# A change to a kernel

A Trainium2 kernel in Tile. Each change is traced through the code before it is run; then its result is given, and at the end why.

## The inputs

From the reference program:

~~~python
kernel_name = 'mk_gnn_resnorm_d1_gnn_r8_b42399'
_drawn_inputs = setup_inputs
def setup_inputs(seed: int=0):
    np.random.seed(seed)
    _w = jnp.asarray
    def _rec_inputs():
        import jax
        import jax.numpy as jnp
        _gk = jax.random.key(seed)
        x = -0.000202 + 1 * jax.random.normal(jax.random.fold_in(_gk, 1), (12500, 128), jnp.float32)
        _s = jax.random.randint(jax.random.fold_in(_gk, 2), (200000,), 0, 12500, jnp.int32)
        _d = jax.random.randint(jax.random.fold_in(_gk, 3), (200000,), 0, 12500, jnp.int32)
        _loop = jnp.arange(12500, dtype=jnp.int32)
        src = jnp.concatenate([_s, _d, _loop])
        dst = jnp.concatenate([_d, _s, _loop])
        _o = jnp.argsort(dst, stable=True)
        src = src[_o]
        dst = dst[_o]
        return (x, src, dst)
    x, src, dst = _rec_inputs()
    def _L0_gnn_setup():
        import jax, jax.numpy as jnp
        import numpy as np
        N_NODES = 6250
        N_EDGES = 100000
        IN_FEAT = 128
        OUT_FEAT = 128
        key = jax.random.key(seed)
        ks = jax.random.split(key, 9)
        s = 1.0 / np.sqrt(IN_FEAT)
        return {'x': jax.random.normal(ks[0], (N_NODES, IN_FEAT), dtype=jnp.float32), 'src': jax.random.randint(ks[1], (N_EDGES,), 0, N_NODES), 'dst': jax.random.randint(ks[2], (N_EDGES,), 0, N_NODES), 'W1': jax.random.uniform(ks[3], (IN_FEAT, OUT_FEAT), jnp.float32, -s, s), 'b1': jax.random.uniform(ks[4], (OUT_FEAT,), jnp.float32, -s, s), 'W2': jax.random.uniform(ks[5], (OUT_FEAT, 1), jnp.float32, -s, s), 'b2': jax.random.uniform(ks[6], (1,), jnp.float32, -s, s), 'W4': jax.random.uniform(ks[7], (IN_FEAT, OUT_FEAT), jnp.float32, -s, s), 'b4': jax.random.uniform(ks[8], (OUT_FEAT,), jnp.float32, -s, s)}
    _L0_gnn_all = _L0_gnn_setup()
    _L0_gnn_in = {k: v for k, v in _L0_gnn_all.items() if k in ('W1', 'b1', 'W2', 'b2', 'W4', 'b4')}
    del _L0_gnn_all
    return {'x': x, 'src': src, 'dst': dst, 'L0_gnn_W1': _L0_gnn_in['W1'], 'L0_gnn_b1': _L0_gnn_in['b1'], 'L0_gnn_W2': _L0_gnn_in['W2'], 'L0_gnn_b2': _L0_gnn_in['b2'], 'L0_gnn_W4': _L0_gnn_in['W4'], 'L0_gnn_b4': _L0_gnn_in['b4']}
def setup_inputs(seed=0):
    import zlib
    import numpy as np
    out = dict(_drawn_inputs(seed))
    spreads = {}
    factors = {'L0_gnn_b1': 26.638}
    for name, (base, spread) in spreads.items():
        noise = np.random.default_rng([zlib.crc32(name.encode()), seed]).standard_normal(out[name].shape)
        drawn = base * np.exp(spread * noise) if base else spread * noise
        out[name] = jnp.asarray(drawn.astype(out[name].dtype))
    for name, factor in factors.items():
        out[name] = (out[name] * factor).astype(out[name].dtype)
    return out
~~~

## The kernel

This version passes the check below. Parts that the changes do not touch are left out, as marked.

~~~python
from contextlib import ExitStack, contextmanager
import concourse.bass as bass
import concourse.tile as tile
from concourse import mybir
from concourse.bass import IndirectOffsetOnAxis, ds
from concourse.masks import make_identity
# ... lines 7 to 12 stand in the diff
OP = mybir.AluOpType
AX = mybir.AxisListType
SP = mybir.EngineType.SP
P = 128
D = 128
K = 8
BE = K * P
SUB = 2
WB = 96
SW = 41
AW = 130
G = 4
TC = 8
TG = 7
NZ = 9
AHEAD = 4
# ... lines 29 to 40 stand in the diff
EPS = 1e-5
@with_exitstack
def gnn_resnorm(
    ctx: ExitStack,
# ... lines 45 to 55 left out
):
    nc = tc.nc
    N = x.shape[0]
    E = src.shape[0]
    E1 = PLAIN * BE
    NS = PLAIN - (E1 - E) // CE
    NF = PLAIN + (E - E1) // CE
# ... lines 63 to 73 left out
    const = ctx.enter_context(tc.tile_pool(name="const", bufs=1))
    dram = ctx.enter_context(tc.tile_pool(name="dram", bufs=1, space=bass.MemoryType.DRAM))
    z = dram.tile([N, 2 * D], F32, name="z")
    ep = ctx.enter_context(tc.tile_pool(name="edges", bufs=1))
    pp = ctx.enter_context(tc.tile_pool(name="placed", bufs=2))
    sets = [(s0, min(P, NS - s0), min(P, NF - s0)) for s0 in range(PLAIN, NS, P)]
# ... lines 80 to 82 left out
    def set_of(s):
        s0 = 0 if s < PLAIN else PLAIN + (s - PLAIN) // P * P
# ... lines 85 to 90 left out
    def load(i):
        s0, n, full = sets[i]
        es = ep.tile([P, CE], I32, name="es")
# ... lines 94 to 122 left out
    ident = const.tile([P, P], F32, name="ident")
# ... lines 124 to 129 left out
    b4_r, b1_r, w2_r = rows["b4_r"], rows["b1_r"], rows["w2_r"]
    b2_c = const.tile([P, 1], F32, name="b2_c")
    nc.sync.dma_start(b2_c, bass.AP(tensor=b2.tensor, offset=b2.offset, ap=[[0, P], [1, 1]]))
    nc.sync.dma_start(wts[:, 1, :], W4)
    src_g = load_first(src, FIRST, MORE)
    dst_g = load_first(dst, FIRST, MORE)
# ... lines 136 to 138 left out
                   allow_small_or_imprecise_dtypes=True)
    iota_p = const.tile([P, 1], F32, name="iota_p")
    nc.gpsimd.iota(iota_p, pattern=[[0, 1]], base=0, channel_multiplier=1,
                   allow_small_or_imprecise_dtypes=True)
# ... lines 143 to 149 stand in the diff
    nc.vector.memset(ones_r, 1.0)
    cps = ctx.enter_context(tc.tile_pool(name="ps_c", bufs=1, space=bass.MemoryType.PSUM))
    fix = cps.tile([P, 512], F32, name="fix")
# ... lines 153 to 168 stand in the diff
            nc.vector.tensor_scalar(c, iota_p, float(n), v, op0=OP.is_ge, op1=OP.mult)
            return c
        ge = [at_least(f"ge{i}", i * SW) for i in range(4)]
# ... lines 172 to 177 left out
        nc.vector.memset(to, 1.0)
        place_c = const.tile([P, 1], F32, name="place_c")
        nc.vector.tensor_add(place_c, ge[1], ge[2])
        nc.vector.tensor_scalar(place_c, place_c, -float(SW), None, op0=OP.mult)
# ... lines 182 to 210 left out
        at = behind[WB:, 3 * SW:3 * SW + 3]
        nc.vector.tensor_scalar(at, lag[WB:, 3 * SW:3 * SW + 3], float(WB - 3 * SW), 4.25,
                                op0=OP.is_equal, op1=OP.mult)
        nc.vector.tensor_scalar(at, at, -4.0, None, op0=OP.add)
        place_w = const.tile([P, 1], F32, name="place_w")
        nc.vector.tensor_scalar(place_w, iota_p, -float(P), None, op0=OP.add)
        node_c = const.tile([P, 1], F32, name="node_c")
        nc.vector.tensor_scalar(node_c, iota_p, float(HT), None, op0=OP.mult)
        nc.vector.tensor_scalar(nid, iota_row[:, :HT], node_c, None, op0=OP.add)
        pair = const.tile([P, P // SUB], BF16, name="pair")
        nc.vector.tensor_add(pair, ident[:, 0::2], ident[:, 1::2])
        turn = []
        for h in range(SUB):
# ... lines 224 to 241 stand in the diff
    def tiles(s):
        return K if s < NF else KT
    def rows_of(s):
        if s < NH:
            t = zbuf[s // 2].rearrange("p k d -> p (k d)")[:, (s % 2) * BE:(s % 2 + 1) * BE]
# ... lines 247 to 250 left out
    def gather(s):
        (src_i, _, _), i = set_of(s)
        for k in range(tiles(s)):
# ... lines 254 to 257 left out
            at = (s * K + k) * 4 * len(chunks) // (NH * K) - 6
            if s < NH and 0 <= at < len(table_steps):
                waits.append((table_steps[at], mybir.DependencyClass.Sync))
# ... lines 261 to 264 left out
            gathers.append(ins)
    base_b = const.tile([1, NK], I32, name="base_b")
    base_f = const.tile([1, NS], F32, name="base_f")
    first_c = const.tile([P, NS], F32, name="first_c")
    base_c = const.tile([P, NK, SUB], F32, name="base_c")
    base_cs = base_c.rearrange("p b h -> p (b h)")
# ... lines 271 to 277 stand in the diff
        nc.vector.tensor_scalar(base_b[:, b0:b1_], base_r[:, c0:c1:SUB], float(N - WB), None,
                                op0=OP.min)
        nc.vector.tensor_copy(base_f[:, c0:c1], base_r[:, c0:c1])
        pb = ps.tile([P, G, P], F32, name="pw").rearrange("p g d -> p (g d)")[:, :c1 - c0]
        nc.tensor.matmul(pb, ones_r, base_f[:, c0:c1], start=True, stop=True)
        first = first_c[:, c0:c1]
        nc.vector.tensor_copy(first, pb)
        for h in range(SUB):
            nc.vector.tensor_scalar(base_c[:, b0:b1_, h], first[:, ::SUB],
                                    float(N - WB), None, op0=OP.min)
        nc.vector.tensor_scalar(first, first, float(N - SW), None, op0=OP.min)
        nc.vector.tensor_sub(far[:, c0:c1], first, base_cs[:, c0:c1])
        nc.vector.memset(far[WB:, c0:c1], 0.25)
# ... lines 291 to 311 left out
    def first_turned(t, ps):
# ... lines 313 to 315 left out
        pt = ps.tile([P, G, P], F32, name="pw")[:, 0, :n]
# ... lines 317 to 320 left out
    def place_first_dst(s0, m, ps, t):
        pt = first_turned(t, ps)
        def spread_k(t):
            t = t[:, s0:s0 + m].rearrange("p (o s) -> p o s", o=1)
            return t.to_broadcast([P, K, m])
        o = const.tile([P, K, FIRST], F32, name="f_o")[:, :, :m]
        nc.vector.tensor_tensor(o, pt, spread_k(first_c), op=OP.subtract)
        r = const.tile([P, K, FIRST], F32, name="f_r")[:, :, :m]
        nc.vector.tensor_tensor(r, pt, spread_k(base_cs), op=OP.subtract)
        for j, t in ((1, r), (2, o)):
            nc.scalar.activation(placed[0][j][:, :, s0:s0 + m], t, AF.Copy)
        check(r, WB)
        check(o, SW)
# ... lines 334 to 340 stand in the diff
        v.tensor_scalar(c[:, 0:1], d0, -float(BIG), float(NOT * BIG), op0=OP.mult, op1=OP.add)
        v.tensor_scalar(c[:, 1:2], d0, -float(N - SW), 0.0, op0=OP.add, op1=OP.max)
        v.tensor_scalar(c[:, 1:2], c[:, 1:2], -float(NOT), None, op0=OP.add)
        v.tensor_scalar(c[:, 2:3], bb, float(N - WB), float(NOT), op0=OP.min, op1=OP.add)
# ... lines 345 to 353 stand in the diff
                               op0=OP.add, op1=OP.add)
        yield
        t = ep.tile([P, CE], F32, name="et")[:n]
        nc.scalar.activation(t, ed[:, :CE], AF.Identity, scale=float(BIG), bias=c[:, 0:1])
        C = CE // 3
        for j in range(3):
# ... lines 360 to 366 stand in the diff
            nc.scalar.activation(step, step, AF.Square, accum_out=b[:, 4 + j:5 + j])
            nc.scalar.activation(q, q, AF.Square, accum_out=b[:, 7 + j:8 + j])
            yield
        v.tensor_add(b[:, 4:5], b[:, 4:5], b[:, 5:6])
        v.tensor_add(b[:, 4:5], b[:, 4:5], b[:, 6:7])
        v.tensor_sub(b[:, 4:5], b[:, 4:5], c[:, 3:4])
        v.memset(b[:, 5:7], 0.0)
# ... lines 374 to 423 stand in the diff
            v.tensor_tensor_scan(count, out_, most[:n].to_broadcast([n, C]),
# ... lines 425 to 440 stand in the diff
                bit = bits[:n, :c2 - c0]
                v.tensor_scalar(bit, w[:, c0:c2], 7 - r, 31,
                                op0=OP.logical_shift_left, op1=OP.arith_shift_right)
                v.scalar_tensor_tensor(u[:, c0:c2], bit, -1, w[:, c0:c2],
                                       op0=OP.bitwise_xor, op1=OP.bitwise_and)
# ... lines 446 to 461 stand in the diff
        f = ep.tile([P, CE], F32, name="es")[:n]
        low = w.bitcast(U16).rearrange("p (e h) -> p e h", h=2)[:, :BE, 0]
        nc.scalar.activation(f[:, :BE], low, AF.Copy)
        yield
        for e, to in ((f, src_i), (t, rel)):
            for k0 in range(0, K, G):
                pt = ps.tile([P, G, P], F32, name="pw")
                for j in range(G):
                    nc.tensor.transpose(pt[:, j, :n], e[:, (k0 + j) * P:(k0 + j + 1) * P],
                                        ident[:n, :n])
                nc.scalar.activation(to[:, k0:k0 + G, :n], pt[:, :, :n], AF.Copy)
# ... lines 473 to 480 stand in the diff
    ) as ps_l:
        parts, blocks = {}, {}
# ... lines 483 to 488 stand in the diff
            xt = zbuf[NX + 3 + h // 2].rearrange("p k d -> p (k d)")
            xt = xt[:, h % 2 * BE:(h % 2 + 1) * BE].rearrange("p (t d) -> p t d", d=D)
            nc.scalar.dma_start(
                xt[:np_, :m, :], x[n0:n0 + np_ * m, :].rearrange("(p t) d -> p t d", t=m))
            return xt
        def table_chunk(c, xt):
            n0, np_, m = chunks[c]
            zt = zbuf[NX + c % 3]
            py = ps_h.tile([P, K, D], F32, name="ph")
            for g0 in range(0, m, G):
                g = min(G, m - g0)
                px = ps_l.tile([P, G, P], F32, name="pd" if g0 else "pw")
# ... lines 501 to 507 stand in the diff
                                          start=True, stop=True)
                table_steps.append(pe)
            dve = nc.vector.tensor_copy(zt[:np_, :m, :D], py[:np_, :m, :])
            act = nc.scalar.activation(zt[:np_, :m, D:], xt[:np_, :m, :], AF.Copy)
# ... lines 512 to 515 left out
        def after(instructions):
            with ExitStack() as stack:
                for i in instructions:
                    stack.enter_context(tc.issue_after(i.ins))
                yield
        def load_block(b):
            base = nc.values_load(base_b[0:1, b:b + 1], engines=[SP], min_val=0, max_val=N - WB,
                                  skip_runtime_bounds_check_because="base_b is at most N - WB")
            xw = wp.tile([P, D], F32, name="xw", bufs=5)
            nc.sync.dma_start(xw[:WB], x[ds(base, WB), :])
            blocks[b] = {"base": base, "xw": xw}
            if b * SUB >= PLAIN:
                (_, _, rows_d), i = set_of(b * SUB)
                to_all = wp.tile([P, SUB, BE], BF16, name="to_all")
                nc.sync.dma_start(
# ... lines 531 to 543 stand in the diff
            nc.tensor.transpose(pw[:, :WB], d["xw"][:WB], ident[:WB, :WB])
            xwT = wp.tile([P, P], F32, name="xwT")
            nc.scalar.activation(xwT[:, :WB], pw[:, :WB], AF.Copy)
            pw = ps_l.tile([P, G, P], F32, name="pw")[:, :2, :]
            nc.tensor.matmul(pw[:WB], xwT[:, :WB], wts, start=True, stop=False)
            nc.tensor.matmul(pw[:WB, 1, :], ones_b[:, :WB], b4_3, start=False, stop=True)
            yu = yu_buf[b % len(yu_buf)]
            nc.scalar.activation(yu[:WB], pw[:WB], AF.Copy)
            d.update(u=yu[:, 1, :], yb=yu[:, 0, :])
            d["y3"] = part_y(b * SUB, SUB, d["yb"])
        def part_y(s, ns, yb):
            py = ps_l.tile([P, G, P], F32, name="pw")[:, :ns, :]
            for h in range(ns):
                pick = wp.tile([P, P], F32, name="pick")
# ... lines 558 to 569 left out
        def one_hot(s, half):
# ... lines 571 to 574 left out
            if s < PLAIN:
                (_, _, off), i = set_of(s)
                pd = ps_l.tile([P, G, P], F32, name="pd")
                pd = pd.rearrange("p k e -> p (k e)").bitcast(BF16)
                pd = pd.rearrange("p (k e) -> p k e", e=P)[:, :G, :]
# ... lines 580 to 585 left out
            elif half == 0:
                n = tiles(s)
                b, h = divmod(s, SUB)
                at = blocks[b]["to_all"].rearrange("p h (k e) -> p h k e", e=P)
                gap = oh[:3 * SW, :n, :]
                nc.scalar.activation(gap, at[:3 * SW, h, :n, :], AF.Abs, bias=away[:3 * SW])
                nc.scalar.activation(gap, gap, AF.Relu, scale=-1.0, bias=1.0)
        def spread_y(s):
            d = parts[s]
            b, h = divmod(s, SUB)
            d["ph"] = ps_h.tile([P, K, D], F32, name="ph")
            for k in range(tiles(s) if s >= NH else 0):
                nc.tensor.matmul(d["ph"][:, k, :], d["oh"][:, k, :], blocks[b]["y3"][h],
                                 start=True, stop=True)
# ... lines 600 to 606 stand in the diff
        def both(s):
            d = parts[s]
            b, h = divmod(s, SUB)
            for k0 in range(0, K, G):
# ... lines 611 to 617 stand in the diff
                    nc.tensor.matmul(ph, d["oh"][:, k0 + j, :], blocks[b]["y3"][h],
                                     start=True, stop=False)
                    nc.tensor.matmul(ph, xT[:, j, :], wneg, start=False, stop=True)
        def weights(s):
            n = tiles(s)
# ... lines 623 to 629 stand in the diff
                nc.vector.scalar_tensor_tensor(
                    h, d["ph"], 0.0, w2_f.to_broadcast([P, K, D]), op0=OP.max, op1=OP.mult)
            else:
                ph = d["ph"][:, :n, :]
                nc.vector.tensor_sub(ph, ph, zs[:, :n, :D])
                nc.vector.scalar_tensor_tensor(
# ... lines 636 to 683 stand in the diff
            b, h = divmod(s, SUB)
            bd = blocks[b]
# ... lines 686 to 694 stand in the diff
                                        None, op0=OP.is_equal)
                terms.append((sh[:WB, :WB], carry[0][:WB]))
            for i, (one, w) in enumerate(terms):
                nc.tensor.matmul(pa, one, w, start=h == 0 and i == 0,
                                 stop=h == 1 and i == len(terms) - 1)
            if h:
                total(b)
        def total(b):
            d = blocks[b]
            pa = d["pa"][:WB]
            a = wp.tile([P, AW], F32, name="a")
            nc.scalar.activation(a[:WB], pa, AF.Copy)
# ... lines 707 to 711 left out
        def normalize(b):
            d = blocks.pop(b)
            nc.vector.tensor_sub(own[:WB], own[:WB], d["a"][:WB, :D])
            if not batch:
                batch.append((wp.tile([P, LB, D], F32, name="v"),
                              wp.tile([P, LB, 2], F32, name="mv"), []))
            v, mv, of = batch[0]
# ... lines 719 to 726 left out
            if len(of) == LB or left < 3:
                m = len(of)
                sd = wp.tile([P, LB], F32, name="sd")
                nc.scalar.activation(sd[:WB, :m], mv[:WB, :m, 1], AF.Sqrt, bias=eps_c[:WB])
                nc.vector.reciprocal(sd[:WB, :m], sd[:WB, :m])
                ready.extend((base, v[:WB, j, :], mv[:WB, j, 0:1], sd[:WB, j:j + 1])
                             for j, base in enumerate(of))
                batch.clear()
            for _ in range(min(1 if left >= 12 else 3, len(ready))):
                base, vb, mean, rstd = ready.pop(0)
                o = wp.tile([P, D], F32, name="o", bufs=3)
                nc.vector.tensor_scalar(o[:WB], vb, mean, rstd, op0=OP.subtract, op1=OP.mult)
                nc.sync.dma_start(out[ds(base, WB), :], o[:WB])
            assert left or not ready
        def fetch(b):
            if b < NK:
# ... lines 743 to 748 stand in the diff
            done.append(table_chunk(c, xts[c]))
        first = place_first_src(0, FIRST, ps_l, src_f)
        gathered = [0]
# ... lines 752 to 762 left out
        with after(done[1]):
            place_first_dst(0, FIRST, ps_l, dst_f)
            place_c, m12, m2, yu_buf, behind, ones_b, b4_3, hot_c = constants()
            place_w = hot_c[0]
# ... lines 767 to 775 left out
        with after(done[7]):
            bases(FIRST, NS, ps_l)
            check_bases()
            place_first_src(FIRST, MORE, ps_l, src_g)
            place_first_dst(FIRST, MORE, ps_l, dst_g)
        turns = {s0 - P + AHEAD: i for i, (s0, _, _) in enumerate(sets) if i}
        edges = {}
        with after(done[9]):
            window(0)
            for s in (0, 1):
                one_hot(s, 0)
# ... lines 787 to 804 stand in the diff
                fetch(b + 2)
                if b + 1 < NK:
                    window(b + 1)
            if s + AHEAD < NS:
                gather(s + AHEAD)
            if s >= NH and s + 2 < NS:
# ... lines 811 to 820 stand in the diff
                if s == NS - 1:
                    weighted.append(weigh(s))
            if s % SUB == 0 and b > 1:
                with after(weighted if s == NS else []):
                    normalize(b - 2)
            if s % SUB and b + 1 in hot_blocks:
# ... lines 827 to 829 left out
            if s + 2 < NS and tiles(s + 2) > G:
                one_hot(s + 2, 1)
            if s % SUB == 0 and b + 1 in hot_blocks:
# ... lines 833 to 843 stand in the diff
            normalize(NK - 1)
    bad_i = const.tile([P, 1], I32, name="bad_i")
    with tc.tile_pool(name="post_ps", bufs=1, space=bass.MemoryType.PSUM) as pps:
        one = const.tile([P, 1], F32, name="one")
        nc.vector.tensor_reduce(one, bad, AX.X, OP.max)
        pb = pps.tile([P, P], F32, name="pb2")
        nc.tensor.transpose(pb, one.to_broadcast([P, P]), ident)
        nc.vector.tensor_reduce(one, pb, AX.X, OP.max)
        nc.vector.tensor_scalar(bad_i, one, 0.0, None, op0=OP.is_gt)
    flag = nc.values_load(bad_i[0:1, 0:1], min_val=0, max_val=1)
    with tc.If(flag > 0):
        any_dst(tc, x, out, src, dst, wneg, wts, b1, W2, b2_c, b4, b4_r, ident, iota_row, iota_p, eps_c)
def any_dst(tc, x, out, src, dst, wneg, wts, b1, W2, b2_c, b4, b4_r, ident, iota_row, iota_p, eps_c):
    nc = tc.nc
    N = x.shape[0]
    E = src.shape[0]
    NT = -(-N // P)
    NF = N // P
    NR = (NT + 1) * P
    groups = [(t, min(TG, NF - t), P) for t in range(0, NF, TG)]
    if N % P:
        groups.append((NF, 1, N % P))
    with tc.tile_pool(name="g_dram", bufs=1, space=bass.MemoryType.DRAM) as dram:
        z = dram.tile([NR, 2 * D], F32, name="z")
        acc = dram.tile([NR, AW], F32, name="acc")
        with tc.tile_pool(name="g_pre", bufs=1) as ep:
# ... lines 870 to 879 left out
        with tc.tile_pool(name="g_tab", bufs=2) as tp, tc.tile_pool(
            name="g_tab_ps", bufs=2, space=bass.MemoryType.PSUM
        ) as tps:
            for t0, nt, n in groups:
                xs = tp.tile([P, TG, D], F32, name="gx")
# ... lines 885 to 890 left out
                for j in range(nt):
                    px = tps.tile([P, P], F32, name="gpx")
                    nc.tensor.transpose(px[:, :n], xs[:n, j, :], ident[:n, :n])
                    xT = tp.tile([P, P], F32, name="gxT")
# ... lines 895 to 899 left out
        with tc.tile_pool(name="gen1", bufs=1) as g1, tc.tile_pool(
            name="gen", bufs=2
        ) as gp, tc.tile_pool(name="gen_ps", bufs=2, space=bass.MemoryType.PSUM) as gps:
# ... lines 903 to 907 left out
            w2_r = g1.tile([P, D], F32, name="w2_r")
# ... lines 909 to 911 left out
            def block(e0, n_k, n_p):
# ... lines 913 to 921 left out
                for k, n in enumerate([n_p] * n_k):
# ... lines 923 to 931 left out
                    hs = gp.tile([P, D], F32, name="ghs")
                    lg = gp.tile([P, 1], F32, name="glg")
# ... lines 934 to 940 left out
                    pd = gps.tile([P, P], F32, name="gpd")
# ... lines 942 to 952 left out
                    nc.vector.scalar_tensor_tensor(
                        e[:n, :n], same[:n, :n], 1.0, lower[:n, :n], op0=OP.mult, op1=OP.mult,
                        accum_out=c[:n, 0:1])
# ... lines 956 to 958 left out
                    to = gp.tile([P, 1], I32, name="gto")
# ... lines 960 to 963 left out
            whole = E // BE * BE
# ... lines 965 to 970 left out
        with tc.tile_pool(name="g_fin", bufs=2) as fp, tc.tile_pool(
            name="g_fin_ps", bufs=2, space=bass.MemoryType.PSUM
        ) as fps:
            for t0, nt, n in groups:
                for j in range(nt):
# ... lines 976 to 978 left out
                    xs = fp.tile([P, D], F32, name="fx")
                    nc.sync.dma_start(xs[:n], x[r0:r0 + n, :])
                    px = fps.tile([P, P], F32, name="fpx")
                    nc.tensor.transpose(px[:, :n], xs[:n], ident[:n, :n])
                    xT = fp.tile([P, P], F32, name="fxT")
# ... lines 984 to 1007 left out
def kernel(**inputs):
# ... lines 1009 to 1013 left out
    for name in _INS:
        a = _np.ascontiguousarray(inputs[name])
        arrays[f"in_{name}_dram"] = a
        args.append(nc.dram_tensor(f"in_{name}_dram", a.shape, mybir.dt.from_np(a.dtype), kind="ExternalInput").ap())
    shape = tuple(inputs['x'].shape)
    args.append(nc.dram_tensor("out_0_dram", shape, F32, kind="ExternalOutput").ap())
# ... lines 1020 to 1023 left out
~~~

## The check

Each version is built for the chip and then run in the instruction-level simulator with its race detector on. The run must end, and the outputs must be finite and agree with the reference within bounds. A version can fail by a data race, a semaphore race, a deadlock, NaN or inf, wrong values, a read of memory that it has not written, or a refusal by the build. The simulator fills memory that was never written with NaN and refuses most reads of bytes that still belong to an earlier tile. Tile gives a tile its slot at its first write; tiles of one tag take their slots in the order in which the code first writes them, while other ready work may be reordered; a deadlock over slots is found when the kernel is built.

## Change 1, to the kernel above

~~~diff
--- before.py
+++ after.py
@@ -7,6 +7,7 @@
 from concourse._compat import with_exitstack
 F32 = mybir.dt.float32
 BF16 = mybir.dt.bfloat16
+F16 = mybir.dt.float16
 I32 = mybir.dt.int32
 U16 = mybir.dt.uint16
 AF = mybir.ActivationFunctionType
@@ -29,12 +30,15 @@
 LB = 6
 NH = 8
 FIRST = P // K
-MORE = 2
+MORE = 4
 PLAIN = FIRST + MORE
 HS = 64
+HR = 2
+HB = 8
+LAST = 96
 HT = 9
 HOT = P * HT
-CE = 1116
+CE = 1182
 PM = 31
 BIG = 1 << 16
 NOT = P
@@ -143,7 +147,8 @@
     lag = const.tile([P, P], F32, name="lag")
     nc.gpsimd.iota(lag, pattern=[[-1, P]], base=0, channel_multiplier=1,
                    allow_small_or_imprecise_dtypes=True)
-    wneg = const.tile([P, D], F32, name="wneg")
+    wni = const.tile([P, 2, D], F32, name="wni")
+    wneg = wni[:, 0, :]
     eps_c = const.tile([P, 1], F32, name="eps_c")
     nc.vector.memset(eps_c, EPS)
     ones_r = const.tile([1, P], F32, name="ones_r")
@@ -153,16 +158,17 @@
     iota_f = fix[:, :WB].rearrange("p (o m) -> p o m", o=1)
     own = fix[:, WB:WB + D]
     nid = fix[:, WB + D:WB + D + HT]
-    bits = fix[:, WB + D + HT:WB + D + HT + 186 + 64].bitcast(I32)
-    gate = fix[:, 512 - 3 * K:].rearrange("p (i k) -> p i k", k=K)
+    bits = fix[:, WB + D + HT:512 - 2 * K].bitcast(I32)
+    gate = fix[:, 512 - 2 * K:].rearrange("p (i k) -> p i k", k=K)
     w2_f = w2_r.rearrange("p (o m) -> p o m", o=1)
     YB = WB + 3
     oh_buf = [const.tile([P, K, P], BF16, name=f"oh{i}") for i in range(2)]
-    to = const.tile([P, P], F32, name="to")
+    to = const.tile([P, HR, P], F32, name="to")
     away = const.tile([P, 1], F32, name="away")
     def constants():
         nc.vector.tensor_copy(ident_b, ident)
         nc.vector.tensor_scalar_mul(wneg, wts[:, 0, :], -1.0)
+        nc.vector.tensor_copy(wni[:, 1, :], ident)
         nc.scalar.activation(fix[:, :WB], iota_row[:, :WB], AF.Copy)
         def at_least(name, n, v=1.0):
             c = const.tile([P, 1], F32, name=name)
@@ -224,18 +230,25 @@
             turn.append(const.tile([P, 1], F32, name=f"turn{h}"))
             nc.vector.tensor_reduce(turn[h], ident[:, h::2], AX.X, OP.add)
         most = const.tile([P, 1], F32, name="most")
-        nc.vector.memset(most, float(SW + HS))
+        nc.vector.memset(most, float(SW + HR * HS))
         apart = const.tile([P, PM], F32, name="apart")
         nc.vector.tensor_scalar(apart, iota_row[:, :PM], 2048.0, None, op0=OP.mult)
+        aparts = [apart]
+        for r in range(1, HR):
+            a = const.tile([P, PM], F32, name=f"apart{r}")
+            nc.vector.tensor_scalar(a, apart, -float(r * HOT), None, op0=OP.add)
+            aparts.append(a)
         return (place_c, m12, m2, yu_buf, behind, ones_b, b4_3,
-                (place_w, pair, turn, apart, most))
-    wx_buf = [const.tile([P, K, AW], F32, name=f"wx{i}") for i in range(3)]
+                (place_w, pair, turn, aparts, most))
+    wx_buf = [const.tile([P, K, AW], F32, name=f"wx{i}") for i in range(2)]
     for t in wx_buf:
         nc.vector.memset(t[:, :, D + 1:], 1.0)
-    wxh_buf = [const.tile([P, AW], F32, name=f"wxh{i}") for i in range(3)]
+    wxh_buf = [const.tile([P, HR, AW], F32, name=f"wxh{i}") for i in range(2)]
     for t in wxh_buf:
-        nc.vector.memset(t[:, D + 1:], 1.0)
-    hot_t = const.tile([P, HT, 2 * D], F32, name="hot_t")
+        nc.vector.memset(t[:, :, D + 1:], 1.0)
+    tabs = const.tile([P, HR, HT, 3, D], BF16, name="tabs")
+    xT_buf = [const.tile([P, G, P], F32, name=f"xT{i}") for i in range(HR)]
+    of_buf = const.tile([P, 2, HT // 3, HB * HS], BF16, name="of")
     hots = {}
     zbuf = [const.tile([P, K, 2 * D], F32, name=f"zbuf{i}") for i in range(NZ)]
     NX = NH // 2
@@ -271,7 +284,7 @@
     far = const.tile([P, NS], F32, name="far")
     step_c = const.tile([P, NK], F32, name="step_c")
     nc.vector.memset(step_c[:, 0:1], 0.0)
-    bad = const.tile([P, 12 + 13 * len(sets)], F32, name="bad")
+    bad = const.tile([P, 12 + 14 * len(sets)], F32, name="bad")
     nc.vector.memset(bad, 0.0)
     def bases(c0, c1, ps):
         b0, b1_ = c0 // SUB, c1 // SUB
@@ -334,7 +347,7 @@
     def place(i, ps, es, ed, bb):
         s0, n, full = sets[i]
         es, ed, bb = es[:n], ed[:n], bb[:n]
-        pair, turn, apart, most = hot_c[1:]
+        pair, turn, aparts, most = hot_c[1:]
         v = nc.vector
         c = ep.tile([P, 6], F32, name="col")[:n]
         d0, nxt = ed[:, 0:1], ed[:, CE:]
@@ -345,9 +358,9 @@
         v.tensor_sub(c[:, 2:3], d0, c[:, 2:3])
         v.tensor_sub(c[:, 3:4], nxt, d0)
         v.tensor_scalar(c[:, 5:6], c[:, 2:3], -float(P), None, op0=OP.add)
-        b = bad[:n, 12 + 13 * i:25 + 13 * i]
+        b = bad[:n, 12 + 14 * i:26 + 14 * i]
         v.tensor_scalar(b[:, 0:1], c[:, 3:4], -float(SW - 1), None, op0=OP.add)
-        v.tensor_scalar(b[:full, 1:2], c[:full, 3:4], -1.0, float(CE - BE - HS),
+        v.tensor_scalar(b[:full, 1:2], c[:full, 3:4], -1.0, float(CE - BE - HR * HS),
                         op0=OP.mult, op1=OP.add)
         v.tensor_scalar(b[:, 2:3], c[:, 2:3], -1.0, -float(NOT), op0=OP.mult, op1=OP.add)
         v.scalar_tensor_tensor(b[:full, 3:4], c[:full, 2:3], float(NOT - WB + 1), c[:full, 3:4],
@@ -360,7 +373,7 @@
             at = slice(j * C, (j + 1) * C)
             step = ps.tile([P, G, P], F32, name="pw").rearrange("p g d -> p (g d)")[:n, :C]
             v.tensor_sub(step, ed[:, j * C + 1:(j + 1) * C + 1], ed[:, at])
-            q = ep.tile([P, C], F32, name="eq")[:n]
+            q = ep.tile([P, P * G], F32, name="eq")[:n, :C]
             v.tensor_sub(q, es[:, at], ed[:, at])
             v.tensor_mul(q, q, step)
             v.scalar_tensor_tensor(t[:, at], step, 0.0, t[:, at], op0=OP.is_equal, op1=OP.mult)
@@ -374,50 +387,64 @@
         v.tensor_add(t, t, es)
         yield
         key = ep.tile([P, CE + 1], F32, name="ed")[:n, :CE]
-        v.tensor_tensor(
-            key.rearrange("p (a m) -> p a m", m=PM), t.rearrange("p (a m) -> p a m", m=PM),
-            apart[:n].rearrange("p (o m) -> p o m", o=1).to_broadcast([n, CE // PM, PM]), op=OP.add)
-        yield
-        v.scalar_tensor_tensor(key, es, float(HOT), key, op0=OP.is_lt, op1=OP.mult)
-        yield
-        top = ep.tile([P, HS], F32, name="top")[:n]
-        for j in range(0, HS, 8):
-            v.max(top[:, j:j + 8], key)
+        hi = ep.tile([P, HR, HS], F16, name="hi")[:n]
+        hd = ep.tile([P, HR, HS], BF16, name="hd")[:n]
+        hrel = pp.tile([P, HR, P // SUB], F32, name="hrel")
+        nb = -(-n // SUB)
+        for r in range(HR):
+            apart = aparts[r][:n]
+            whole = CE // PM * PM
+            v.tensor_tensor(
+                key[:, :whole].rearrange("p (a m) -> p a m", m=PM),
+                t[:, :whole].rearrange("p (a m) -> p a m", m=PM),
+                apart.rearrange("p (o m) -> p o m", o=1).to_broadcast([n, CE // PM, PM]), op=OP.add)
+            if whole < CE:
+                v.tensor_tensor(key[:, whole:], t[:, whole:], apart[:, :CE - whole], op=OP.add)
             yield
-            v.match_replace(key, top[:, j:j + 8], key, -1.0)
+            if r:
+                v.scalar_tensor_tensor(key, es, float(r * HOT), key, op0=OP.is_ge, op1=OP.mult)
+                yield
+            v.scalar_tensor_tensor(key, es, float((r + 1) * HOT), key, op0=OP.is_lt, op1=OP.mult)
             yield
-        v.tensor_scalar(b[:full, 12:13], top[:full, HS - 1:], -1.0, float(NOT * BIG),
-                        op0=OP.mult, op1=OP.add)
-        hs = ep.tile([P, CE // 3], I32, name="eq")[:n, :4 * HS].rearrange("p (a m) -> p a m", m=HS)
-        ti = hs[:, 3, :]
-        v.tensor_copy(ti, top)
-        v.tensor_scalar(hs[:, 0, :], ti, 2047, None, op0=OP.bitwise_and)
-        v.tensor_scalar(hs[:, 1, :], ti, BIG.bit_length() - 1, None, op0=OP.logical_shift_right)
-        hd = ep.tile([P, 2, HS], F32, name="hd")[:n]
-        v.tensor_copy(hd[:, 0, :], hs[:, 0, :])
-        v.tensor_scalar(hd[:, 1, :], hs[:, 1, :], c[:, 5:6], None, op0=OP.add)
-        hot_d = dram.tile([P, 2, HS], F32, name=f"hot_d{i}")
-        nc.sync.dma_start(hot_d[:n, :, :], hd)
-        hr = ep.tile([P, SUB * HS], BF16, name="hr")[:n]
-        for h in range(SUB):
-            v.tensor_scalar(hr[:, h * HS:(h + 1) * HS], hd[:, 1, :], turn[h][:n], None, op0=OP.mult)
-        nb = -(-n // SUB)
-        pt = ps.tile([P, G, P], F32, name="pw")[:, 0, :nb]
-        nc.tensor.matmul(pt, hr, pair[:n, :nb], start=True, stop=True)
-        hrel = pp.tile([P, P // SUB], F32, name="hrel")
-        nc.scalar.activation(hrel[:, :nb], pt, AF.Copy, bias=float(P))
-        hots[s0] = hot_d, hrel
-        yield
+            top = ep.tile([P, HS], F32, name="top")[:n]
+            for j in range(0, HS, 8):
+                v.max(top[:, j:j + 8], key)
+                yield
+                v.match_replace(key, top[:, j:j + 8], key, -1.0)
+                yield
+            v.scalar_tensor_tensor(t, key, 0.0, t, op0=OP.is_ge, op1=OP.mult)
+            v.tensor_scalar(b[:full, 12 + r:13 + r], top[:full, HS - 1:], -1.0, float(NOT * BIG),
+                            op0=OP.mult, op1=OP.add)
+            hs = ep.tile([P, P * G], I32, name="eq")[:n, :4 * HS]
+            hs = hs.rearrange("p (a m) -> p a m", m=HS)
+            ti = hs[:, 3, :]
+            v.tensor_copy(ti, top)
+            v.tensor_scalar(hs[:, 0, :], ti, 2047, None, op0=OP.bitwise_and)
+            v.tensor_scalar(hs[:, 1, :], ti, BIG.bit_length() - 1, None, op0=OP.logical_shift_right)
+            v.tensor_copy(hi[:, r, :], hs[:, 0, :])
+            v.tensor_scalar(hd[:, r, :], hs[:, 1, :], c[:, 5:6], None, op0=OP.add)
+            hr = ep.tile([P, SUB * HS], BF16, name="hr")[:n]
+            for h in range(SUB):
+                v.tensor_scalar(hr[:, h * HS:(h + 1) * HS], hd[:, r, :], turn[h][:n], None,
+                                op0=OP.mult)
+            pt = ps.tile([P, G, P], F32, name="pw")[:, 0, :nb]
+            nc.tensor.matmul(pt, hr, pair[:n, :nb], start=True, stop=True)
+            nc.scalar.activation(hrel[:, r, :nb], pt, AF.Copy, bias=float(P))
+            yield
+        hot_s = dram.tile([HR, P, HS], F16, name=f"hot_s{i}")
+        hot_r = dram.tile([P, HR, HS], BF16, name=f"hot_r{i}")
+        nc.sync.dma_start(hot_s[:, :n, :].rearrange("r p e -> p r e"), hi)
+        nc.sync.dma_start(hot_r[:n], hd)
+        hots[s0] = hot_s, hot_r, hrel, n
         w = ep.tile([P, CE], I32, name="ew")[:n]
         C = CE // 6
         for j in range(6):
             at = slice(j * C, (j + 1) * C)
             pw = ps.tile([P, G, P], F32, name="pw").rearrange("p g d -> p (g d)")[:n]
-            kept, count = pw[:, :C], pw[:, C:2 * C]
-            v.tensor_scalar(kept, t[:, at], float(NOT * BIG), None, op0=OP.is_ge)
-            q = ep.tile([P, 2 * C], F32, name="eq")[:n]
-            keep, out_ = q[:, :C], q[:, C:]
-            v.scalar_tensor_tensor(keep, key[:, at], 0.0, kept, op0=OP.is_ge, op1=OP.mult)
+            count = pw[:, :C]
+            q = ep.tile([P, P * G], F32, name="eq")[:n]
+            keep, out_ = q[:, :C], q[:, C:2 * C]
+            v.tensor_scalar(keep, t[:, at], float(NOT * BIG), None, op0=OP.is_ge)
             v.scalar_tensor_tensor(w[:, at], t[:, at], float((2 * NOT - 1) * BIG), keep,
                                    op0=OP.min, op1=OP.mult)
             v.tensor_scalar(out_, keep, -1.0, 1.0, op0=OP.mult, op1=OP.add)
@@ -425,16 +452,20 @@
                                  c[:, 4:5] if j else 0.0, op0=OP.add, op1=OP.min)
             v.tensor_copy(c[:, 4:5], count[:, C - 1:])
             move = out_.bitcast(I32)
-            v.scalar_tensor_tensor(move, count, float(BIG << 8), keep, op0=OP.mult, op1=OP.mult)
-            v.tensor_tensor(w[:, at], w[:, at], move, op=OP.bitwise_or)
+            far_on = pw[:, C:2 * C]
+            v.tensor_mul(far_on, count, keep)
+            v.scalar_tensor_tensor(keep, count, float(LAST), keep, op0=OP.is_ge, op1=OP.mult)
+            v.scalar_tensor_tensor(move, keep, -float(P + LAST), far_on, op0=OP.mult, op1=OP.add)
+            v.scalar_tensor_tensor(w[:, at], move, 24, w[:, at], op0=OP.logical_shift_left,
+                                   op1=OP.bitwise_or)
             yield
         v.tensor_sub(b[:full, 10:11], c[:full, 4:5], c[:full, 3:4])
-        v.tensor_scalar(b[:full, 10:11], b[:full, 10:11], -float(HS), None, op0=OP.add)
+        v.tensor_scalar(b[:full, 10:11], b[:full, 10:11], -float(HR * HS), None, op0=OP.add)
         v.tensor_scalar(b[:full, 11:12], b[:full, 10:11], -1.0, None, op0=OP.mult)
-        C = CE // 6
-        for r in range((SW + HS).bit_length()):
+        assert SW + HR * HS < LAST + P
+        for r, m in enumerate([1 << r for r in range(7)] + [LAST]):
             u = ep.tile([P, CE], I32, name="ew" if r % 2 else "et")[:n]
-            m = 1 << r
+            C = bits.shape[1] - m
             for c0 in range(0, CE, C):
                 c2 = min(c0 + C + m, CE)
                 c1 = c2 - m
@@ -446,16 +477,18 @@
                 v.copy_predicated(u[:, c0:c1].bitcast(F32), bit[:, m:m + c1 - c0],
                                   w[:, c0 + m:c1 + m].bitcast(F32))
                 yield
+                if c2 == CE:
+                    break
             w = u
         to = ep.tile([P, CE + 1], I32, name="ed")[:n, :BE]
         v.tensor_scalar(to, w[:, :BE], BIG.bit_length() - 1, 2 * NOT - 1,
                         op0=OP.logical_shift_right, op1=OP.bitwise_and)
-        off = ep.tile([P, BE], BF16, name="off")
+        off = ep.tile([P, P * G], F32, name="eq").bitcast(BF16)
         nc.scalar.activation(off[:n], to, AF.Identity, bias=c[:, 1:2])
         rows_d = dram.tile([P, BE], BF16, name=f"off_d{i}")
         nc.sync.dma_start(rows_d[:n, :], off[:n])
         yield
-        t = ep.tile([P, CE], F32, name="ew")[:n]
+        t = ep.tile([P, CE], F32, name="et")[:n]
         nc.scalar.activation(t[:, :BE], to, AF.Identity, bias=c[:, 2:3])
         src_i = pp.tile([P, K, P], I32, name="src_i")
         rel = pp.tile([P, K, P], BF16, name="rel")
@@ -473,8 +506,6 @@
                 yield
         placed[s0] = src_i, rel, rows_d
     with tc.manual_schedule(engines={SP}), tc.tile_pool(name="work", bufs=2) as wp, tc.tile_pool(
-        name="tab", bufs=2
-    ) as tp, tc.tile_pool(
         name="ps_h", bufs=2, space=bass.MemoryType.PSUM
     ) as ps_h, tc.tile_pool(
         name="ps_l", bufs=1, space=bass.MemoryType.PSUM
@@ -483,6 +514,10 @@
         carry = [None]
         batch = []
         ready = []
+        xTs = []
+        def next_xT():
+            xTs.append(xT_buf[len(xTs) % len(xT_buf)])
+            return xTs[-1]
         def table_load(c):
             n0, np_, m = chunks[c]
             h = c % 4
@@ -501,7 +536,7 @@
                 for j in range(g):
                     pe = nc.tensor.transpose(px[:, j, :np_], xt[:np_, g0 + j, :], ident[:np_, :np_])
                 table_steps.append(pe)
-                xT = tp.tile([P, G, P], F32, name="txT")
+                xT = next_xT()
                 nc.scalar.activation(xT[:, :g, :np_], px[:, :g, :np_], AF.Copy)
                 for j in range(g):
                     pe = nc.tensor.matmul(py[:np_, g0 + j, :], xT[:, j, :np_], wts[:, 0, :],
@@ -531,13 +566,21 @@
                     to_all.rearrange("p h e -> p (h e)"),
                     rows_d[i:i + SUB, :].rearrange("(o h) e -> o (h e)", o=1).to_broadcast([P, SUB * BE]))
                 blocks[b]["to_all"] = to_all
-                (hot_d, _), j = hot_set(b)
-                hot_all = wp.tile([P, SUB, 2, HS], F32, name="hot_all")
+                (hot_s, hot_r, _, n), _ = hot_set(b)
+                hot_rel = wp.tile([P, SUB, HR, HS], BF16, name="hot_rel")
                 nc.sync.dma_start(
-                    hot_all.rearrange("p h a e -> p (h a e)"),
-                    hot_d[i:i + SUB, :, :].rearrange("(o h) a e -> o (h a e)", o=1).to_broadcast(
-                        [P, SUB * 2 * HS]))
-                blocks[b]["hot_all"] = hot_all
+                    hot_rel.rearrange("p h r e -> p (h r e)"),
+                    hot_r[i:i + SUB].rearrange("(o h) r e -> o (h r e)", o=1).to_broadcast(
+                        [P, SUB * HR * HS]))
+                blocks[b]["hot_rel"] = hot_rel
+                for r in range(HR):
+                    i0, m = hot_batch(r, i, n)
+                    if i == i0:
+                        t = hot_src[r] = wp.tile([P, HB * HS], F16, name=f"hot_src{r}", bufs=1)
+                        nc.sync.dma_start(
+                            t[:, :m * HS],
+                            hot_s[r, i:i + m, :].rearrange("(o p) e -> o (p e)", o=1).to_broadcast(
+                                [P, m * HS]))
         def window(b):
             d = blocks[b]
             pw = ps_l.tile([P, G, P], F32, name="pw")[:, 0, :]
@@ -600,7 +643,7 @@
         def one_hot_w(s):
             n = tiles(s)
             (_, rel, _), i = set_of(s)
-            ow = wp.tile([P, K, WB], F32, name="ow", bufs=3)[:, :n, :]
+            ow = wp.tile([P, K, WB], F32, name="ow", bufs=2)[:, :n, :]
             nc.vector.tensor_tensor(ow, iota_f.to_broadcast([P, n, WB]),
                                     rel[:, :n, i:i + 1].to_broadcast([P, n, WB]), op=OP.is_equal)
             parts[s]["ow"] = ow
@@ -611,7 +654,7 @@
                 px = ps_l.tile([P, G, P], F32, name="pw")
                 for j in range(G):
                     nc.tensor.transpose(px[:, j, :], rows_of(s)[:, k0 + j, :], ident)
-                xT = tp.tile([P, G, P], F32, name="txT")
+                xT = next_xT()
                 nc.scalar.activation(xT, px, AF.Copy)
                 for j in range(G):
                     ph = d["ph"][:, k0 + j, :]
@@ -623,7 +666,7 @@
             d = parts[s]
             zs = rows_of(s)
             xs = zs if s < NH else zs[:, :, D:]
-            wx = wx_buf[s % 3]
+            wx = wx_buf[s % 2]
             h = d["ph"]
             if s < NH:
                 both(s)
@@ -636,48 +679,90 @@
                     h[:, :n, :], ph, 0.0, w2_f.to_broadcast([P, n, D]), op0=OP.max, op1=OP.mult)
             lg = wp.tile([P, K], F32, name="lg")
             summed = nc.vector.tensor_reduce(lg[:, :n], h[:, :n, :], AX.X, OP.add)
-            nc.scalar.activation(gate[:, s % 3, :n], lg[:, :n], AF.Sigmoid, bias=b2_c)
+            nc.scalar.activation(gate[:, s % 2, :n], lg[:, :n], AF.Sigmoid, bias=b2_c)
             nc.scalar.activation(wx[:, :n, D], lg[:, :n], AF.Sigmoid, bias=b2_c)
             return summed
         def weigh(s):
             n = tiles(s)
             zs = rows_of(s)
             xs = zs if s < NH else zs[:, :, D:]
-            w = gate[:, s % 3, :n].rearrange("p (k e) -> p k e", e=1)
-            return nc.vector.tensor_tensor(wx_buf[s % 3][:, :n, :D], xs[:, :n, :],
+            w = gate[:, s % 2, :n].rearrange("p (k e) -> p k e", e=1)
+            return nc.vector.tensor_tensor(wx_buf[s % 2][:, :n, :D], xs[:, :n, :],
                                            w.to_broadcast([P, n, D]), op=OP.mult)
         def hot_set(b):
             s0 = PLAIN + (b * SUB - PLAIN) // P * P
             return hots[s0], (b * SUB - s0) // SUB
+        def hot_batch(r, i, n):
+            lead = r * HB // HR
+            i0 = (i + lead) // HB * HB - lead
+            return max(i0, 0), min(i0 + HB, n) - max(i0, 0)
+        def tables():
+            xs = of_buf.rearrange("p a t e -> p (a t e)").bitcast(F32)[:, :HT * D]
+            xs = xs.rearrange("p (t d) -> p t d", d=D)
+            for r in range(HR):
+                nc.sync.dma_start(
+                    xs, x[r * HOT:(r + 1) * HOT, :].rearrange("(p t) d -> p t d", t=HT))
+                for c in range(3):
+                    nc.scalar.activation(tabs[:, r, :, c, :], xs, AF.Copy)
+                    if c < 2:
+                        nc.vector.tensor_sub(xs, xs, tabs[:, r, :, c, :])
+        def hot_fetch(b, groups):
+            (_, _, _, n), j = hot_set(b)
+            for r in reversed(range(HR)):
+                i0, m = hot_batch(r, j * SUB, n)
+                if i0 != j * SUB:
+                    continue
+                w = m * HS
+                at_once = (0, 1, 2) if 0 in groups else ()
+                for g in at_once if j == 0 and r else groups:
+                    if g == 0:
+                        hot_x[r] = ps_l.tile([P, G, P], F32, name="pd").rearrange("p g e -> p (g e)")
+                    of = of_buf[:, g % 2, :, :w]
+                    T = HT // 3
+                    nc.vector.tensor_tensor(
+                        of, hot_src[r][:, :w].rearrange("p (o e) -> p o e", o=1).to_broadcast([P, T, w]),
+                        nid[:, g * T:(g + 1) * T].rearrange("p (t e) -> p t e", e=1).to_broadcast(
+                            [P, T, w]), op=OP.is_equal)
+                    for t in range(T):
+                        for c in range(3):
+                            nc.tensor.matmul(
+                                hot_x[r][:, :w], tabs[:, r, g * T + t, c, :], of[:, t, :],
+                                start=g == 0 and t == 0 and c == 0,
+                                stop=g == 2 and t == T - 1 and c == 2)
+                    if g == 2:
+                        nc.scalar.activation(
+                            xT_buf[r].rearrange("p g e -> p (g e)")[:, :w], hot_x[r][:, :w], AF.Copy)
         def hot_one_hot(b):
-            d = blocks[b]
-            at = d["hot_all"].rearrange("p h (o a) e -> p o a h e", o=1)
-            d["of"] = wp.tile([P, HT, P], F32, name="of", bufs=1)
-            nc.vector.tensor_tensor(
-                d["of"].rearrange("p t (h e) -> p t h e", e=HS),
-                at[:, :, 0, :, :].to_broadcast([P, HT, SUB, HS]),
-                nid.rearrange("p (t o e) -> p t o e", o=1, e=1).to_broadcast([P, HT, SUB, HS]),
-                op=OP.is_equal)
-            nc.vector.tensor_scalar(to[:WB].rearrange("p (h e) -> p h e", e=HS), at[:WB, 0, 1, :, :],
+            at = blocks[b]["hot_rel"].rearrange("p h r e -> p r h e")
+            nc.vector.tensor_scalar(to[:WB].rearrange("p r (h e) -> p r h e", e=HS), at[:WB],
                                     place_w[:WB], None, op0=OP.is_equal)
         def hot_rows(b):
             d = blocks[b]
-            d["px"] = ps_l.tile([P, G, P], F32, name="pd")[:, :2, :]
-            for t in range(HT):
-                nc.tensor.matmul(d["px"], d["of"][:, t, :], hot_t[:, t, :], start=t == 0, stop=False)
-            nc.tensor.matmul(d["px"][:, 0, :], to[:YB], d["yb"][:YB], start=False, stop=True)
+            (_, _, _, n), j = hot_set(b)
+            px = ps_l.tile([P, G, P], F32, name="pd").rearrange("p (r a) e -> p r a e", a=2)
+            d["px"] = px
+            for r in range(HR):
+                i0, _ = hot_batch(r, j * SUB, n)
+                xT = xT_buf[r][:, (j * SUB - i0) // SUB, :]
+                nc.tensor.matmul(px[:, r], xT, wni, start=True, stop=False)
+                nc.tensor.matmul(px[:, r, 0, :], to[:YB, r, :], d["yb"][:YB], start=False, stop=True)
         def hot_weights(b):
-            (_, hrel), j = hot_set(b)
+            (_, _, hrel, _), j = hot_set(b)
             d = blocks[b]
             wx = d["wxh"] = wxh_buf[b % len(wxh_buf)]
-            h = wp.tile([P, D], F32, name="hh", bufs=1)
-            lg = wp.tile([P, 1], F32, name="lgh")
-            nc.vector.scalar_tensor_tensor(
-                h, d["px"][:, 0, :], 0.0, w2_r, op0=OP.max, op1=OP.mult, accum_out=lg)
-            nc.scalar.activation(wx[:, D:D + 1], lg, AF.Sigmoid, bias=b2_c)
-            nc.scalar.activation(wx[:, :D], d["px"][:, 1, :], AF.Copy, scale=wx[:, D:D + 1])
-            d["owh"] = wp.tile([P, WB], F32, name="owh", bufs=3)
-            nc.vector.tensor_scalar(d["owh"], fix[:, :WB], hrel[:, j:j + 1], None, op0=OP.is_equal)
+            lg = wp.tile([P, HR], F32, name="lgh")
+            for r in range(HR):
+                h = wp.tile([P, D], F32, name="hh", bufs=1)
+                nc.vector.scalar_tensor_tensor(
+                    h, d["px"][:, r, 0, :], 0.0, w2_r, op0=OP.max, op1=OP.mult,
+                    accum_out=lg[:, r:r + 1])
+            nc.scalar.activation(wx[:, :, D], lg, AF.Sigmoid, bias=b2_c)
+            for r in range(HR):
+                nc.scalar.activation(wx[:, r, :D], d["px"][:, r, 1, :], AF.Copy,
+                                     scale=wx[:, r, D:D + 1])
+            d["owh"] = wp.tile([P, HR, WB], F32, name="owh")
+            nc.vector.tensor_tensor(d["owh"], iota_f.to_broadcast([P, HR, WB]),
+                                    hrel[:, :, j:j + 1].to_broadcast([P, HR, WB]), op=OP.is_equal)
         def add_up(s):
             n = tiles(s)
             d = parts.pop(s)
@@ -686,9 +771,9 @@
             if h == 0:
                 bd["pa"] = ps_l.tile([P, AW], F32, name="pa")
             pa = bd["pa"][:WB]
-            terms = [(d["ow"][:, k, :], wx_buf[s % 3][:, k, :]) for k in range(n)]
+            terms = [(d["ow"][:, k, :], wx_buf[s % 2][:, k, :]) for k in range(n)]
             if h and b in hot_blocks:
-                terms.append((bd["owh"], bd["wxh"]))
+                terms.extend((bd["owh"][:, r, :], bd["wxh"][:, r, :]) for r in range(HR))
             if h and carry[0] is not None:
                 sh = wp.tile([P, P], F32, name="sh")
                 nc.vector.tensor_scalar(sh[:WB, :WB], lag[:WB, :WB], step_c[:WB, b:b + 1],
@@ -743,6 +828,7 @@
                 load_block(b)
         hot_blocks = range(PLAIN // SUB, NK)
         xts, done = [], []
+        hot_src, hot_x = {}, {}
         def chunk():
             c = len(done)
             xts.extend(table_load(i) for i in range(len(xts), min(c + 3, len(chunks))))
@@ -787,18 +873,16 @@
                 one_hot(s, 1)
                 if s == 0:
                     spread_y(0)
-        for s in range(NS + 2):
+        for s in range(NS + 1):
             if s in turns:
                 edges[s + 3] = turns[s], load(turns[s])
             if s in edges:
                 i, loaded = edges.pop(s)
                 steps = place(i, ps_l, *loaded)
             if s == NH:
-                nc.sync.dma_start(
-                    hot_t, z[:HOT, :].rearrange("(p t) d -> p t d", t=HT))
-                nc.scalar.activation(hot_t[:, :, :D], hot_t[:, :, :D], AF.Copy, scale=-1.0)
+                tables()
             if s % 2 == 0 or s < PLAIN - 3:
-                for _ in range(4 if s < PLAIN - 4 else 1):
+                for _ in range(5 if s < PLAIN - 4 else 1):
                     next(steps, None)
             b = s // SUB
             if s % SUB == 0:
@@ -811,10 +895,8 @@
                 one_hot(s + 2, 0)
             if s + 1 < NS:
                 spread_y(s + 1)
-            if s < NS - 1:
+            if s < NS:
                 one_hot_w(s)
-            if s == NS - 2:
-                one_hot_w(s + 1)
             if s < NS:
                 summed = weights(s)
                 weighted = [summed]
@@ -833,11 +915,14 @@
                 hot_one_hot(b + 1)
             if s < NS - 1:
                 weigh(s)
-            if s > 1:
+            if s > 0:
                 with after(weighted if s >= NS else []):
-                    add_up(s - 2)
+                    add_up(s - 1)
             if s % SUB == 0 and b + 1 in hot_blocks:
+                hot_fetch(b + 1, (2,))
                 hot_rows(b + 1)
+            if s % SUB and b + 2 in hot_blocks:
+                hot_fetch(b + 2, (0, 1))
             if s % 2 and s > PLAIN - 3:
                 next(steps, None)
         with after(weighted):
~~~

### Trace

1. Hunks in order.
- Constants: `F16`, `MORE=4` (PLAIN 20), `HR=2`, `HB=8`, `LAST=96`, `CE=1182`.
- `wneg` becomes `wni[:, 0, :]`; `bits` and `gate` are re-cut inside bank `fix`; `to` becomes `[P, HR, P]`.
- `aparts` is added; `wx_buf` and `wxh_buf` go to two; `tabs`, `xT_buf`, `of_buf` replace `hot_t` and pool `tab`; `bad` gets 14 columns a set.
- `place`: two hot rounds, `hot_s`/`hot_r`, a new shift byte, eight shift rounds, tags `eq` and `et` reused.
- `load_block`: `hot_rel`, `hot_src{r}`; `ow` drops to two.
- New `tables`, `hot_batch`, `hot_fetch`; `hot_one_hot`, `hot_rows`, `hot_weights`, `add_up` are rewritten.
- Main loop: `NS + 1` trips, five place steps early, `add_up(s - 1)`, `hot_fetch` on tag `pd`.

2. Sizes. E = 412500 and E1 = 20480, so 392020 edges remain. NS = 20 + 332 = 352, even; NF = 351. CE divides into 3×394 and 6×197. The last slot holds 392020 − 331·1182 = 778 edges. Sets start at 20, 148, 276 with n = 128, 128, 76.

3. Bank `fix`: 96 + 128 + 9 = 233, `bits` 263 wide, `gate` 16: 512 words exactly. In `place`, `count` and `far_on` use 2·197 = 394 of 512. Each of those DVE instructions has at most one PSUM tensor input.

4. Keys. t is at most about 256·65536; `apart` adds up to 30·2048 − r·1152, still under 2^16, so integers stay exact in fp32. The low 11 bits are src − r·1152, in 0..1151, exact in F16. `hd` = d − base − 128, a small integer, exact in BF16, and matches `place_w` = p − 128. 38·31 = 1178, and the four-column tail is added by `if whole < CE`. Keys outside the range become 0 and survive `op0=OP.is_ge`; replaced ones are −1 and zero t.

5. Shift byte. Counts reach 41 + 128 = 169. For count ≥ 96, count − 224 shifted left by 24 gives bit 31 plus count − 96 (at most 73); below that, at most 95. Can the FP32 `copy_predicated` meet a NaN pattern? The exponent's upper seven bits never reach 127, so no. Rounds 1..64 then 96 restore the count. For a pair with c_i < 96 ≤ c_j, the partial shift difference is at most c_j − 96, less than c_j − c_i, so no elements collide.

6. Shift chunks. C = 263 − m. For m = 96, c0 runs 0, 167, ..., 1002; the last ends at 1182 and `if c2 == CE: break` stops before a negative range. c2 − c0 is at most 263, the width of `bits`. Eight rounds end in tag `ew`, so `t` moving to `et` avoids live `w`. `off` is 512 F32 words viewed as 1024 BF16, equal to BE.

7. Does `place` finish before `load_block(10)` at s = 16? Yields: 1 + 3 + 1, then 19 + 20, then 6, then chunks 5·6 + 6 + 7 = 43, then 1 + 1 + 4: 99, so 100 calls. The loop gives 16·5 + 1 = 81. Calls before the loop are in left-out lines. The former version needed 79 calls with 14·4 + 1 = 57 by s = 14, and read `placed` there too, so at least 22 came before; 81 + 22 = 103. Later sets get 118 calls (s = 27 to 144, and 155 to 272). This holds.

8. Tag `pd`, one slot. At s = 17 `hot_fetch(10, (0, 1))`: j = 0, r = 1 goes first with groups 0, 1, 2 and is copied out; r = 0 then opens its tile and leaves it after group 1. At s = 18, `one_hot(20, ·)` is past PLAIN, so no `pd` there. Then group 2 closes, the ACT copy releases the slot, and `hot_rows(10)` takes it. At odd s the next fetch comes after the left-out block guarded by `if s % SUB and b + 1 in hot_blocks:`, where `hot_weights` must sit, as no printed line calls it. Elsewhere r = 0 starts at i % 8 = 0 and r = 1 at i % 8 = 4, so only one tile is open. No slot cycle appears.

9. Accumulation flags. `hot_x[r]` has one start over 27 matmuls in a whole bank; matmuls of other tiles use other banks. In `hot_rows`, r = 1's start clears bits after r = 0's group has finished; data remain, as the Trainium skill's PSUM page says `first_mm` clears bits only. Widths: 8·64 = 512 columns, one bank; the first r = 1 batch has 256.

10. Values. `tabs` holds three BF16 parts; `xs` is row 9p + t, matching `nid`. `xs` is 1152 words over `of_buf`'s 1536, written at s = 8, read before `of` is written at 17; tracked on one tile. `wni[:, 1]` is written in `constants`, giving x beside −xW. `xT_buf` serves `both` only for s < 8 and fetch from 17.

11. Two-slot rotation. `add_up(s - 1)` reads `wx_buf[(s-1)%2]` at s; `weights(s + 1)` rewrites it later. `ow` has s and s − 1 live. `owh` of b + 1 is written at 2b + 1, read at 2b + 4, and its slot retaken at 2b + 5. `hot_src` is loaded two iterations before its group 2 and retaken eight later. The last `add_up(351)` runs at s = 352, then `normalize(175)`.

12. Last slot. Its padding comes from left-out `load`. In round r = 1 about 754·0.092 ≈ 70 real keys (spread 8) stand against 64 extracted. Should there be fewer, zero keys would be replaced by −1 and ordinary edges dropped; `b[:full, ...]` excludes that row. Whether padding supplies r = 1 keys is not printed; the expected count is above 64, so this remains a risk, not a finding.

13. Space. Additions of about 21.6 KB (`tabs` 13824 B, `hot_src` 2048 B, and others) stand against about 19.5 KB removed (`hot_t` 9216 B, a `wx` 4160 B, `ow` 3072 B, `off` 2048 B, and others). The net is near 2 KB; the total cannot be formed from the printed lines.

14. Forecast. No certain fault emerges. The riskiest new access is the `pd` tile held across an iteration, closed by the copy under `if g == 2:` before `hot_rows(b + 1)`. Residual risks are the last slot's second hot round and the unseen space total. A pass is expected.

Verdict before the run: it passes the check (chance of passing: 73 in 100).

### Result

The version passed the check. It also gave the right result on a Trainium2 chip.

## Why change 1 passed

A near version deadlocked:

~~~text
DeadlockException: Deadlock detected!
Tile hot_src1_3086 (needed by I-3087, InstDMACopy from kernel.py::581) is waiting for a slot of tag 'hot_src1' (without tag= or offset=, a tile's tag is its name) of pool 'work' (bufs=1); all of that tag's slots are held by hot_src1_2674.
Tile pd_2866 (needed by I-2868, InstMatmult from kernel.py::728) is waiting for a slot of tag 'pd' (without tag= or offset=, a tile's tag is its name) of pool 'ps_l' (bufs=1); all of that tag's slots are held by pd_2845.
[cut]
~~~

From that version to this one (the hunks that bear on the fault; 4 others are left out):

~~~diff
--- before.py
+++ after.py
@@ -710,10 +709,11 @@
         def hot_fetch(b, groups):
             (_, _, _, n), j = hot_set(b)
-            for r in range(HR):
+            for r in reversed(range(HR)):
                 i0, m = hot_batch(r, j * SUB, n)
                 if i0 != j * SUB:
                     continue
                 w = m * HS
-                for g in groups:
+                at_once = (0, 1, 2) if 0 in groups else ()
+                for g in at_once if j == 0 and r else groups:
                     if g == 0:
                         hot_x[r] = ps_l.tile([P, G, P], F32, name="pd").rearrange("p g e -> p (g e)")
~~~

Tag `pd` has one slot, since pool `ps_l` has `bufs=1`, and at the start of a set `hot_batch` returns `i0 = 0` for both rounds (for r = 1 through `max(i0, 0)`). In the passing version `for r in reversed(range(HR))` takes r = 1 first, and `at_once if j == 0 and r else groups` runs its groups 0, 1 and 2 together. The copy under `if g == 2:` then reads the tile out before r = 0 opens its own; the later call with `(2,)` gets an empty `at_once` for r = 1.

The near version ran r = 0 first with groups (0, 1). Its `pd` tile stayed open until group 2, yet r = 1 asked for a second `pd` tile in the same call. Likely that pair is `pd_2845`, which holds the slot, and `pd_2866`, which waits for it and is needed by I-2868, a matmul. The wait on `hot_src1_3086` would follow: `hot_src1_2674` could not be released before r = 1's remaining groups read it.

The deciding rule, from the message and the code: with one slot, a second tile of a tag cannot be first written until the first is released, and the build deadlocks where that release itself waits for work on the second tile; here r = 0's group 2 rewrites the half `of_buf[:, g % 2]` that r = 1's group 0 matmuls, waiting for the `pd` slot, have still to read. Away from set starts, r = 0 opens at i % 8 = 0 and r = 1 at 4.

The trace in hindsight. The forecast was right. Step 8 decided it, with the order r = 1 first, copied out, then r = 0.

Step 11 is false for r = 1 at the start of a set. "retaken eight later": the first r = 1 batch covers 4 rows, two blocks, so `hot_src1` is loaded at s = 16 and again at s = 20, four later; a 128-row set also ends with such a batch. "two iterations before its group 2": there group 2 runs at s = 17, one iteration after the load.

Step 7 rested on left-out calls before the loop, step 8 on the unseen `hot_weights` call, steps 12 and 13 on unseen padding and space. The result settles the build, space and schedule; for step 12 it shows only that the outputs stayed within bounds for the inputs checked, not whether real keys or padding filled the 64.

To carry over. When a change keeps an accumulation tile of a one-slot tag open across calls, find the trip where two batches start together, such as the first of each set, and check that one is read out before the other is first written.
